# A change to a kernel

A Trainium2 kernel in raw Bass. Each change is traced through the code before it is run; then its result is given, and at the end why.

## The inputs

From the reference program:

~~~python
kernel_name = 'mk_cond_seq_d1_seqx_r4_8a4a62'
~~~

The reference program's inputs, by name, type and shape:

~~~text
x: float32 [16, 256, 256]
cond_1024: float32 [16, 256]
L0_cond_adaln_mamba_w: float32 [256, 768]
L0_cond_adaln_mamba_b: float32 [768]
L0_cond_adaln_mlp_w: float32 [256, 768]
L0_cond_adaln_mlp_b: float32 [768]
L0_cond_mlp_w1: float32 [256, 512]
L0_cond_mlp_w2: float32 [256, 512]
L0_cond_mlp_w3: float32 [512, 256]
L0_cond_fwd_in_w: float32 [256, 1024]
L0_cond_fwd_xproj_w: float32 [512, 640]
L0_cond_fwd_dt_bias: float32 [512]
L0_cond_fwd_A_log: float32 [512, 64]
L0_cond_fwd_D: float32 [512]
L0_cond_fwd_out_w: float32 [512, 256]
L0_cond_bwd_in_w: float32 [256, 1024]
L0_cond_bwd_xproj_w: float32 [512, 640]
L0_cond_bwd_dt_bias: float32 [512]
L0_cond_bwd_A_log: float32 [512, 64]
L0_cond_bwd_D: float32 [512]
L0_cond_bwd_out_w: float32 [512, 256]
~~~

## The kernel

This version passes the check below. Parts that the changes do not touch are left out, as marked.

~~~python
import concourse.bass as bass
from concourse import mybir
from contextlib import ExitStack
fp32 = mybir.dt.float32
bf16 = mybir.dt.bfloat16
ALU = mybir.AluOpType
ACT = mybir.ActivationFunctionType
BATCH, SEQ, DM = 16, 256, 256
COND = 256
DI, DS = 512, 64
MLP = 512
EPS = 1e-5
P = 128
CB = 2
# ... lines 15 to 17 left out
MB = DM // P
CK = COND // P
JB = DI // P
DIRS = 2
PASSES = DIRS * CH
TC = 32
NCH = SEQ // TC
TT = 16
NTB = TC // TT
RT = 4
SPN = P // TT
STEPS = RT // 2 * SPN
SD = 2 * TT
QT = 4
QG = TC // QT
JP = NCH * STEPS
PAIRS = JP // 2
PW = DI + 2 * DS
# ... lines 36 to 40 left out
def identity_matrix(pool, tile, made, n):
    pool.memset(tile, 1.0).then_inc(made, 1)
    pool.wait_ge(made, n + 1)
    pool.affine_select(out=tile, in_=tile, compare_op=ALU.is_equal, fill=0.0, base=0,
                       pattern=[[-1, P]], channel_multiplier=1).then_inc(made, 1)
def main_phase(nc, x, cond, w_mod, b_mod, w_in, w_xp, dt_bias, a_log, mod, scr):
    ctx = ExitStack()
    with ctx:
# ... lines 49 to 54 left out
        NDA, NPR, NDD, NM, NDT = 4, 4, 5, 4, 3
        QR = P // RT
# ... lines 57 to 64 left out
        ac = sb("b_ac", [P, DIRS, SPN, DS])
        aw = sb("b_aw", [P, DIRS, SPN, CB, DS])
        bw = sb("b_bw", [P, 2, NTB, CB * DS])
        ur = sb("b_ur", [P, 2, NTB, P])
        dr = sb("b_dr", [P, 2, SPN, TC])
# ... lines 70 to 77 left out
        u0 = sb("b_u0", [P, 2, JB, SPN, TT])
        hs = sb("b_hs", [P, SPN, SD, TC, 2])
        cw = sb("b_cw", [P, 2, QT, QG * QR])
        ysb = sb("b_ysb", [P, 2, DI])
        win = sb("b_win", [P, MB, 2 * DI])
        wxp = sb("b_wxp", [P, JB, PW])
        dtb = sb("b_dtb", [P, DIRS, JB])
        xn = sb("b_xn", [P, TB, DM])
        stats = sb("b_stats", [P, TB, 6])
        mv = sb("b_mv", [P, TB, 2])
        rstd = sb("b_rstd", [P, TB])
        hT = sb("b_hT", [P, DIRS, MB, T])
        xs = sb("b_xs", [P, JB, T])
        th = sb("b_th", [P, 2, T])
        sd = sb("b_sd", [P, JB, T])
        pre = sb("b_pre", [P, 2, T])
        ey = sb("b_ey", [P, T])
        wy = sb("b_wy", [P, T])
        ln = sb("b_ln", [P, T])
        less = sb("b_less", [P, 1])
        us = sb("b_us", [P, 2, T])
        uT = sb("b_uT", [P, 2, TB, P])
        bc = sb("b_bc", [P, T])
        bt = sb("b_bt", [P, CB, TB // CB, CB, DS])
        early = hs[:, :, :, :, :].rearrange("p v d t k -> p (v d t k)")
        wmod = early[:, 0:2 * CK * 3 * DM].rearrange("p (m k n) -> p m k n", m=2, k=CK)
        condT = early[:, 4096:4096 + CK * BATCH].rearrange("p (k b) -> p k b", k=CK)
        bmod = early[:, 6144:6144 + NMOD]
        u = pb("b_u", [P, 2, 2, H])
# ... lines 107 to 112 stand in the diff
        a_loaded = sem("b_a_loaded")
        a_exp = sem("b_a_exp")
        a_done = sem("b_a_done")
        cleared = sem("b_cleared")
        u_loaded = [sem(f"b_u_loaded{n}") for n in range(2)]
        b_loaded = [sem(f"b_b_loaded{n}") for n in range(2)]
        d_loaded = [sem(f"b_d_loaded{n}") for n in range(2)]
        c_loaded = [sem(f"b_c_loaded{n}") for n in range(2)]
        f_loaded = [sem(f"b_f_loaded{n}") for n in range(2)]
        u0_made = sem("b_u0_made")
        hm_made = sem("b_hm_made")
        ud_made = sem("b_ud_made")
        dd_made = sem("b_dd_made")
        cw_made = sem("b_cw_made")
        u_done = [sem(f"b_u_done{n}") for n in range(RT)]
        e_done = [sem(f"b_e_done{n}") for n in range(RT)]
        exp_done = sem("b_exp_done")
        e0_done = sem("b_e0_done")
        hin_made = sem("b_hin_made")
        carried = sem("b_carried")
        scanned = sem("b_scanned")
        summed = sem("b_summed")
        y_read = sem("b_y_read")
        y_stored = [sem(f"b_y_stored{n}") for n in range(2)]
        mod_loaded = sem("b_mod_loaded")
        mod_ps = sem("b_mod_ps")
        mod_done = sem("b_mod_done")
        x_loaded = sem("b_x_loaded")
        win_loaded = sem("b_win_loaded")
        wxp_loaded = sem("b_wxp_loaded")
        dtb_loaded = sem("b_dtb_loaded")
        counted = sem("b_counted")
        summary = sem("b_summary")
        veps_made = sem("b_veps_made")
        root_ln = sem("b_root_ln")
        rstd_made = sem("b_rstd_made")
        xn_made = sem("b_xn_made")
        full = sem("b_full")
        freed = sem("b_freed")
        raised = sem("b_raised")
        silu_made = sem("b_silu_made")
        bent = sem("b_bent")
        logged = sem("b_logged")
        nd_made = sem("b_nd_made")
        dt_made = sem("b_dt_made")
        u_made = sem("b_u_made")
        xs_stored = [sem(f"b_xs_stored{n}") for n in range(JB)]
        sz_stored = [sem(f"b_sz_stored{n}") for n in range(JB)]
        dt_stored = [sem(f"b_dt_stored{n}") for n in range(JB)]
        ut_stored = [sem(f"b_ut_stored{n}") for n in range(2)]
        c_stored = sem("b_c_stored")
        b_stored = sem("b_b_stored")
        SCAN0, EXP0, DIAG0, CW0, Y0, CARRY0 = 32, 4, 16, 4, 1, 4
# ... lines 166 to 181 stand in the diff
        def first_job(q):
# ... lines 183 to 200 stand in the diff
            return at
        def share_banks():
            free_at, held_by = [-9.0] * NDT, [None] * NDT
            bank, before = {}, {}
            def give(what, until):
                n = min(range(NDT), key=lambda b: free_at[b])
                bank[what], before[what] = n, held_by[n]
                free_at[n], held_by[n] = until, what
            for slot in range(-2, PASSES * JP):
                for h in range(2):
                    if slot + 2 < PASSES * JP:
# ... lines 212 to 224 stand in the diff
            return p * (2 * JP) + (unit + 1 + EXP0)
        def carried_to(p, j):
            return p * CSTEPS + (j - STEPS + 1 + CARRY0)
        def hin_to(p, j):
            return p * CSTEPS + (j - STEPS + 1 + CARRY0)
        def loaded_to(p, c, dmas):
            return p * (NCH // 2 * dmas * 16) + (c // 2 + 1) * dmas * 16
        def place(j):
            c, k = divmod(j, STEPS)
            return c, k, k % 2, k // 2
        def wait_steps(n):
            for _ in range(n):
                yield
        with nc.Block() as block:
            @block.sync
            def _(sp):
                def load_x(c):
                    sp.dma_start(xn[:, :, :], x[c * CB:(c + 1) * CB, :, :].rearrange("b (h p) m -> p (b h) m", p=P)
                                 ).then_inc(x_loaded, 16)
                def load_win(q):
                    sp.dma_start(win[:, :, :], w_in[q % DIRS].rearrange("(k p) n -> p k n", p=P)).then_inc(win_loaded, 16)
                def load_wxp(q):
                    sp.dma_start(wxp[:, :, :], w_xp[q % DIRS].rearrange("(k p) n -> p k n", p=P)).then_inc(wxp_loaded, 16)
                def unit(q):
                    base = first_job(q)
                    def channels(what, j):
                        return scr[what][q, j * P:(j + 1) * P, :]
                    def put_xs(j):
                        hold(sp, sp_passed, silu_made, q * SILUS + j + 1)
                        sp.dma_start(channels("xs", j), xs[:, j, :]).then_inc(xs_stored[j], 16)
                    def put_sz(j):
                        hold(sp, sp_passed, silu_made, q * SILUS + JB + j + 1)
# ... lines 257 to 260 left out
                    def put_ut(j):
                        hold(sp, sp_passed, freed, base + UT_JOB[j] + 1)
# ... lines 263 to 275 left out
                    hold(sp, sp_passed, freed, base + BC_JOB[CB - 1] + 1)
# ... lines 277 to 280 left out
                    hold(sp, sp_passed, freed, base + BT_JOB + 1)
# ... lines 282 to 286 left out
                    if q + 1 < PASSES:
                        hold(sp, sp_passed, full, base + DT_JOB[JB - 1] + CB)
# ... lines 289 to 295 left out
                    if q + 1 < PASSES:
                        hold(sp, sp_passed, full, base + UNIT_JOBS)
# ... lines 298 to 300 left out
                def load(p, c):
# ... lines 302 to 306 left out
                    for r in range(RT):
                        for v in range(NTB):
                            sp.dma_start(ur[r * QR:(r + 1) * QR, n, v, :], rows[r][c][v]).then_inc(u_loaded[n], 16)
                    if not first:
                        hold(sp, sp_passed, dd_made, p * PAIRS + ((c - 2) * (STEPS // 2) + STEPS // 2 + DIAG0))
                    for r in range(RT):
                        blk = (r + RT // 2) % RT
                        rows = scr["dt"][p].rearrange("(k v e) (b t) -> k b e v t", k=JB, v=SPN, b=CB)[blk]
                        for b in range(CB):
                            sp.dma_start(dr[r * QR + b * TT:r * QR + (b + 1) * TT, n, :, :],
# ... lines 317 to 320 left out
                    for r in range(RT):
                        for v in range(NTB):
                            sp.dma_start(bw[r * QR:(r + 1) * QR, n, v, :], rows[c][v]).then_inc(b_loaded[n], 16)
# ... lines 324 to 327 left out
                    for b in range(CB):
                        half = slice(b * DS, (b + 1) * DS)
                        sp.dma_start(b0[half, n, :], first_b[b][c][0][half].unsqueeze(1),
                                     allow_slow_non_contiguous=True).then_inc(f_loaded[n], 16)
                        sp.dma_start(u0[half, n, :, :, :].rearrange("p k v d -> p (k v d)"),
                                     first_u[b][c][0:1].broadcast_to((DS, DI))).then_inc(f_loaded[n], 16)
# ... lines 334 to 337 left out
                def store(g):
                    hold(sp, sp_passed, y_read, 4 * (g + 1) + Y0)
# ... lines 340 to 353 left out
                for r in range(RT):
                    blk = (r + RT // 2) % RT
                    for d in range(DIRS):
                        for b in range(CB):
                            sp.dma_start(ac[r * QR + b * TT:r * QR + (b + 1) * TT, d, :, :],
# ... lines 359 to 387 left out
            def _(pool):
                identity_matrix(pool, ident[:], made, 0)
                for n in range(2):
                    pool.memset(cw[:, n, :, :], 0.0).then_inc(made, 1)
# ... lines 392 to 404 left out
                                            ALU.subtract, ALU.mult).then_inc(xn_made, 1)
                def times_sigmoid(q, i):
                    m = q * SILUS + i
                    dst = xs[:, i, :] if i < JB else sd[:, i - JB, :]
                    pool.wait_ge(raised, m + 1)
                    nc.gpsimd.tensor_tensor(dst, dst, th[:, i % 2, :], ALU.mult).then_inc(silu_made, 1)
                def difference(q, j):
                    m = q * JB + j
                    pool.wait_ge(logged, m + 1)
                    nc.gpsimd.tensor_tensor(ey[:, :], wy[:, :], ey[:, :], ALU.subtract).then_inc(nd_made, 1)
                def correction(q, j):
                    m = q * JB + j
                    pool.wait_ge(nd_made, 2 * m + 1)
                    nc.gpsimd.tensor_tensor(ln[:, :], ln[:, :], ey[:, :], ALU.subtract).then_inc(nd_made, 1)
                def sum_dt(q, j):
                    m = q * JB + j
                    pool.wait_ge(nd_made, 2 * m + 2)
                    if j == 0:
                        pool.wait_ge(sz_stored[j], (q + 1) * 16)
                    elif q:
                        pool.wait_ge(sz_stored[j], q * 16)
                    nc.gpsimd.tensor_tensor(sd[:, j, :], pre[:, m % 2, :], ln[:, :], ALU.add).then_inc(dt_made, 1)
                def times_x(q, j):
                    pool.wait_ge(dt_made, q * JB + j + 1)
                    if j >= 2:
                        pool.wait_ge(full, first_job(q) + UT_JOB[j - 2] + 1)
                    nc.gpsimd.tensor_tensor(us[:, j % 2, :], sd[:, j, :], xs[:, j, :], ALU.mult).then_inc(u_made, 1)
# ... lines 432 to 442 stand in the diff
                        if norm_next and j == 1:
                            variance(c)
                        elif norm_next and j >= 2:
                            normalise(c, 2 * j - 4)
                        yield from wait_steps(2)
                        correction(q, j)
                        yield from wait_steps(2)
                        if norm_next and j >= 2:
                            normalise(c, 2 * j - 3)
                        yield from wait_steps(2)
                        sum_dt(q, j)
                        yield from wait_steps(4)
# ... lines 455 to 461 stand in the diff
                variance(0)
                for t in range(TB):
                    normalise(0, t)
                for _ in unit(0):
                    pass
                pool.wait_ge(masked, 3)
                def turn_dt(p, i):
                    c, v = divmod(i, STEPS // 2)
                    if v == 0:
                        pool.wait_ge(d_loaded[c % 2], loaded_to(p, c, D_DMAS))
                    pool.wait_ge(scanned, scanned_to(p, 2 * (i - NDD) + 1))
                    nc.gpsimd.tensor_tensor(dd[:, (p * PAIRS + i) % NDD, :, :], dr[:, c % 2, v:v + 1, :].broadcast_to((P, TT, TC)),
                                            mask[:, :].unsqueeze(2).broadcast_to((P, TT, TC)), ALU.mult).then_inc(dd_made, 1)
                def turn_u(p, i):
                    c, v = divmod(i, STEPS // 2)
                    if v == 0:
                        pool.wait_ge(u_loaded[c % 2], loaded_to(p, c, U_DMAS))
                    pool.wait_ge(scanned, scanned_to(p, 2 * (i - NPR) + 1))
                    shape = (P, NTB, TT, TT)
                    nc.gpsimd.tensor_tensor(ud[:, i % NPR, :, :, :],
                                            ur[:, c % 2, :, v * TT:(v + 1) * TT].unsqueeze(3).broadcast_to(shape),
                                            mask[:, :].unsqueeze(1).unsqueeze(1).broadcast_to(shape), ALU.mult).then_inc(ud_made, 1)
                def spread_c(p, c):
                    n = c % 2
                    g = p * NCH + c
                    pool.wait_ge(c_loaded[n], loaded_to(p, c, C_DMAS))
                    if g >= 2:
                        pool.wait_ge(summed, QT * (2 * g - 2))
                    for b in range(CB):
                        first = b * QG
                        last = first + (QG - 1) * (QR + 1) + 1
                        nc.gpsimd.tensor_tensor(cw[:, n, :, first:last:QR + 1], cr[:, n, :, :],
                                                hmask[:, b:b + 1].unsqueeze(2).broadcast_to((P, QT, QG)), ALU.mult).then_inc(cw_made, 1)
                def first_inputs(p, c, k):
                    pool.wait_ge(f_loaded[c % 2], loaded_to(p, c, F_DMAS))
                    some = u0[:, c % 2, 2 * k:2 * k + 2, :, :].rearrange("p k v d -> p (k v d)")
                    nc.gpsimd.tensor_tensor(some, some, b0[:, c % 2, :].broadcast_to((P, DI // 2)), ALU.mult).then_inc(u0_made, 1)
                    if k:
                        pool.wait_ge(u0_made, 2 * (p * (NCH - 1) + c))
                def carry_in(p, j):
                    c, k, kp, v = place(j)
                    pool.wait_ge(e0_done, p * (2 * CSTEPS) + 2 * (j - STEPS + 1))
                    pool.wait_ge(scanned, scanned_to(p, j - STEPS))
                    nc.gpsimd.tensor_tensor(hm[:, j % NM, :, :].rearrange("p h d -> p (h d)"),
                                            e0[:, j % NM, :, :].rearrange("p h d -> p (h d)"),
                                            hs[:, v, :, TC - 1, kp], ALU.mult).then_inc(hm_made, 1)
                    pool.wait_ge(hm_made, p * CSTEPS + (j - STEPS + 1))
                    pool.wait_ge(carried, carried_to(p, j - NM))
                    nc.gpsimd.tensor_tensor(hin[:, j % NM, :, :], hm[:, j % NM, :, :],
                                            u0[:, c % 2, 2 * kp:2 * kp + 2, v, :], ALU.add).then_inc(hin_made, 1)
                def ahead(p, i, turn, last):
                    if i < PAIRS:
                        turn(p, i)
                    elif not last:
# ... lines 516 to 539 left out
            def _(act):
                act.sem_inc(exp_done, EXP0)
                act.sem_inc(y_read, Y0)
# ... lines 543 to 549 left out
                def modulate(c, k):
                    n = turn_job(c) + k
                    act.wait_ge(full, n + 1)
                    for d in range(DIRS):
                        for b in range(CB):
                            src = job_bank(n)[:, b * SEQ:(b + 1) * SEQ]
                            col = c * CB + b
                            last = nc.scalar.activation(hT[:, d, k, b * SEQ:(b + 1) * SEQ],
                                                        src if d == 0 else src[:, ::-1], ACT.Identity,
# ... lines 559 to 562 left out
                    last.then_inc(freed, 1)
                    yield
                def take_xz(q, i, b):
                    m = q * SILUS + i
                    n = first_job(q) + XZ_JOB[i] + b
                    cols = slice(b * SEQ, (b + 1) * SEQ)
# ... lines 569 to 572 left out
                    elif i > JB:
                        act.wait_ge(dt_stored[i - JB], (q + 1) * 16)
                    elif q:
                        act.wait_ge(dt_stored[0], q * 16)
                    dst = xs[:, i, :] if i < JB else sd[:, i - JB, :]
                    nc.scalar.activation(dst[:, cols], job_bank(n)[:, 0:SEQ], ACT.Copy, scale=0.5)
                    if m >= 2:
                        act.wait_ge(silu_made, m - 1)
                    nc.scalar.activation(th[:, i % 2, cols], job_bank(n)[:, 0:SEQ], ACT.Tanh, scale=0.5).then_inc(freed, 1)
                def plus_one(q, i):
                    act.wait_ge(freed, first_job(q) + XZ_JOB[i] + CB)
                    nc.scalar.activation(th[:, i % 2, :], th[:, i % 2, :], ACT.Identity, bias=1.0).then_inc(raised, 1)
                def take_dt(q, j, b):
                    m = q * JB + j
                    n = first_job(q) + DT_JOB[j] + b
                    cols = slice(b * SEQ, (b + 1) * SEQ)
# ... lines 589 to 594 left out
                    nc.scalar.activation(pre[:, m % 2, cols], job_bank(n)[:, 0:SEQ], ACT.Relu, bias=bias)
                    nc.scalar.activation(ey[:, cols], job_bank(n)[:, 0:SEQ], ACT.Abs, bias=bias).then_inc(freed, 1)
                def log_part(q, j):
                    m = q * JB + j
                    act.wait_ge(freed, first_job(q) + DT_JOB[j] + CB)
# ... lines 600 to 610 left out
                def take_ut(q, j):
                    n = first_job(q) + UT_JOB[j]
# ... lines 613 to 616 left out
                    nc.scalar.activation(uT[:, j % 2, :, :].rearrange("p t d -> p (t d)"), job_bank(n)[:, :],
                                         ACT.Copy).then_inc(freed, 1)
                def take_bc(q, b):
                    n = first_job(q) + BC_JOB[b]
# ... lines 621 to 623 left out
                    nc.scalar.activation(bc[:, b * SEQ:(b + 1) * SEQ], job_bank(n)[:, 0:SEQ], ACT.Copy).then_inc(freed, 1)
                def take_bt(q):
                    n = first_job(q) + BT_JOB
# ... lines 627 to 630 left out
                    for b in range(CB):
                        last = nc.scalar.activation(bt[:, b, :, b, :], job_bank(n)[:, b * half:(b + 1) * half]
                                                    .rearrange("p (t s) -> p t s", s=DS), ACT.Copy)
                    last.then_inc(freed, 1)
                def unit(q):
                    c = q // DIRS + 1
                    norm_next = q % DIRS == 1 and q + 1 < PASSES
                    nc.scalar.preload_act_table_set("exp_and_others")
                    for i in range(JB + 1):
                        take_xz(q, i, 0)
                        yield from wait_steps(2)
                        take_xz(q, i, 1)
                        yield
                        plus_one(q, i)
                        yield
                    yield from wait_steps(2)
                    for j in range(JB):
                        yield from wait_steps(2)
                        take_dt(q, j, 0)
                        yield from wait_steps(4)
                        take_dt(q, j, 1)
                        if j == 0:
                            nc.scalar.preload_act_table_set("natural_log_exp_and_others")
                        logs = log_part(q, j)
                        for _ in range(4):
                            yield
                            next(logs, None)
                        yield
                        if j >= 2:
                            take_ut(q, j - 2)
                        yield
                        if j < CB:
                            take_bc(q, j)
                        elif j == 2:
                            take_bt(q)
                        else:
                            take_ut(q, 2)
                        yield from wait_steps(2)
                        if norm_next and j == 1:
                            root(c)
                        yield from wait_steps(2)
                    nc.scalar.preload_act_table_set("exp_and_others")
                    for i in range(JB + 1, SILUS):
                        take_xz(q, i, 0)
                        yield from wait_steps(2)
                        take_xz(q, i, 1)
# ... lines 677 to 687 stand in the diff
                        for k in range(MB):
                            yield from modulate(c, k)
                            yield from wait_steps(2)
                act.wait_ge(made, 6)
                act.wait_ge(dtb_loaded, 16 * DIRS)
                root(0)
                act.wait_ge(mod_done, 1)
                for k in range(MB):
                    for _ in modulate(0, k):
                        pass
                for _ in unit(0):
                    pass
                act.wait_ge(a_loaded, 16 * RT * DIRS * CB)
                nc.scalar.activation(ac[:, :, :, :], ac[:, :, :, :], ACT.Exp).then_inc(a_exp, 1)
                act.wait_ge(cleared, 1)
                def decay(p, j):
                    c, k, kp, v = place(j)
                    act.wait_ge(scanned, scanned_to(p, j - NDA))
                    if c:
                        act.wait_ge(hin_made, hin_to(p, j - NM))
                    for h in range(2):
                        src = e[bank_of["e", 2 * (p * JP + j) + h]][:, :].rearrange("p (d t) -> p d t", t=TC)
                        act.wait_ge(e_done[2 * (1 - kp) + h], p * (JP // 2) + (j // 2 + 1))
                        if c:
                            nc.scalar.activation(e0[:, j % NM, h, :], src[:, :, 0], ACT.Exp).then_inc(e0_done, 1)
                        nc.scalar.activation(dA[:, j % NDA, h, :, 1:TC], src[:, :, 1:TC], ACT.Exp).then_inc(exp_done, 1)
                def read_y(half):
                    g, f = divmod(half, 2)
                    act.wait_ge(summed, QT * (half + 1))
                    if g >= 2:
# ... lines 718 to 726 stand in the diff
                    for h in range(2):
                        act.wait_ge(u_done[2 * kp + h], p * (JP // 2) + (j // 2 + 1))
                    nc.scalar.activation(u[:, j % 2, :, 0:H:TC], hin[:, j % NM, :, :], ACT.Copy).then_inc(carried, 1)
                def one_pass(p, last, side):
                    for j in range(JP):
                        half = (p * JP + j) // HALF
                        if j >= STEPS:
                            put_carry(p, j)
                        if j + 2 < JP:
                            decay(p, j + 2)
                        elif not last:
                            decay(p + 1, j + 2 - JP)
                        if j % HALF == 0 and half >= 2:
                            read_y(half - 2)
                        next(side, None)
                decay(0, 0)
                decay(0, 1)
                for p in range(PASSES):
                    one_pass(p, p == PASSES - 1, unit(p + 1) if p + 1 < PASSES else wait_steps(0))
                read_y(HALVES - 2)
                read_y(HALVES - 1)
            @block.vector
            def _(dve):
                dve.sem_inc(scanned, SCAN0)
                def statistics(c, t):
                    dve.wait_ge(x_loaded, (c + 1) * 16)
                    if c:
# ... lines 754 to 784 left out
                def scan(p, j):
                    c, k, kp, v = place(j)
# ... lines 787 to 790 left out
                    for h in range(2):
                        dve.wait_ge(u_done[2 * kp + h], p * (JP // 2) + (j // 2 + 1))
                    if c:
                        dve.wait_ge(carried, carried_to(p, j))
                    nc.vector.tensor_tensor_scan(hs[:, v, :, :, kp].rearrange("p d t -> p (d t)"),
                                                 dA[:, j % NDA, :, :, :].rearrange("p h d t -> p (h d t)"),
                                                 u[:, j % 2, :, :].rearrange("p h n -> p (h n)"), 0.0,
                                                 ALU.mult, ALU.add).then_inc(scanned, 1)
                for p in range(PASSES):
                    c = p // DIRS + 1
                    norm_next = p % DIRS == 0 and c < CH
                    for j in range(JP):
                        if norm_next and j in STAT_AT:
                            statistics(c, STAT_AT[j])
                        if norm_next and j in AGGR_AT:
                            aggregate(c, AGGR_AT[j])
                        scan(p, j)
            @block.tensor
            def _(pe):
                pe.wait_ge(mod_loaded, 16 * (CK + 4))
                for m in range(2):
                    for n in range(3 * MB):
                        col = (m * 3 * MB + n) * BATCH
                        for k in range(CK):
                            last = nc.tensor.matmul(u[:, 0, 0, col:col + BATCH], wmod[:, m, k, n * P:(n + 1) * P],
                                                    condT[:, k, :], start=(k == 0), stop=(k == CK - 1))
                last.then_inc(mod_ps, 1)
                pe.wait_ge(made, 6)
                def free_bank(what):
                    kind, n = what
                    if kind == "e":
                        pe.wait_ge(exp_done, exped_to(0, n))
                    else:
# ... lines 824 to 830 stand in the diff
                    n = turn_job(c) + k
                    bank_free(n)
                    pe.wait_ge(xn_made, c * TB + TB)
                    for t in range(TB):
                        last = nc.tensor.transpose(job_bank(n)[:, t * P:(t + 1) * P], xn[:, t, k * P:(k + 1) * P], ident[:])
                    last.then_inc(full, 1)
                def project_xz(q, i, b):
                    n = first_job(q) + XZ_JOB[i] + b
                    bank_free(n)
                    for k in range(MB):
                        last = nc.tensor.matmul(job_bank(n)[:, 0:SEQ], win[:, k, i * P:(i + 1) * P],
                                                hT[:, q % DIRS, k, b * SEQ:(b + 1) * SEQ], start=(k == 0), stop=(k == MB - 1))
                    last.then_inc(full, 1)
                def project(n, cols, b, gap):
                    bank_free(n)
                    for k in range(JB):
                        ins = nc.tensor.matmul(job_bank(n)[:, 0:SEQ], wxp[:, k, cols], xs[:, k, b * SEQ:(b + 1) * SEQ],
                                               start=(k == 0), stop=(k == JB - 1))
                        if k == 1:
                            yield from wait_steps(gap)
                    ins.then_inc(full, 1)
                def project_dt(q, j, b):
                    if j == 0 and b == 0:
                        pe.wait_ge(wxp_loaded, (q + 1) * 16)
                        pe.wait_ge(silu_made, q * SILUS + JB)
                    yield from project(first_job(q) + DT_JOB[j] + b, slice(j * P, (j + 1) * P), b, DT_SPAN - 1)
                def project_bc(q, b):
                    yield from project(first_job(q) + BC_JOB[b], slice(DI, PW), b, BC_SPAN - 1)
                def turn_b(q):
                    n = first_job(q) + BT_JOB
                    bank_free(n)
                    pe.wait_ge(freed, first_job(q) + BC_JOB[CB - 1] + 1)
                    for t in range(TB):
                        last = nc.tensor.transpose(job_bank(n)[:, t * DS:(t + 1) * DS], bc[0:DS, t * P:(t + 1) * P],
                                                   ident[0:DS, 0:DS])
                    last.then_inc(full, 1)
                def turn_inputs(q, j):
                    n = first_job(q) + UT_JOB[j]
                    bank_free(n)
                    pe.wait_ge(u_made, q * JB + j + 1)
                    for t in range(TB):
                        last = nc.tensor.transpose(job_bank(n)[:, t * P:(t + 1) * P], us[:, j % 2, t * P:(t + 1) * P], ident[:])
                    last.then_inc(full, 1)
                def unit(q):
                    pe.wait_ge(win_loaded, (q + 1) * 16)
                    pe.wait_ge(freed, turn_job(q // DIRS) + MB)
                    for i in range(JB + 1):
                        for b in range(CB):
                            project_xz(q, i, b)
                            yield from wait_steps(2)
                    yield from wait_steps(2)
                    for j in range(JB):
                        yield from project_dt(q, j, 0)
                        yield from wait_steps(2)
                        yield from project_dt(q, j, 1)
                        yield from wait_steps(4)
                        if j < CB:
                            yield from project_bc(q, j)
                        elif j == 2:
                            turn_inputs(q, 0)
                            yield from wait_steps(2)
                            turn_b(q)
                        else:
                            turn_inputs(q, 1)
                            yield from wait_steps(2)
                            turn_inputs(q, 2)
                        yield from wait_steps(4)
                    for i in range(JB + 1, SILUS):
                        project_xz(q, i, 0)
# ... lines 900 to 910 stand in the diff
                        for k in range(MB):
                            turn_x(q // DIRS + 1, k)
                            yield from wait_steps(4)
                for k in range(MB):
                    turn_x(0, k)
                for _ in unit(0):
                    pass
                pe.wait_ge(freed, first_job(1))
                pe.wait_ge(mod_done, 1)
                pe.wait_ge(a_done, CB)
                def row(r):
                    return slice(r * QR, (r + 1) * QR)
                def inject(p, j, h, tb):
                    c, k, kp, v = place(j)
                    r = 2 * kp + h
                    dst = u[:, j % 2, h, :].rearrange("p (d w t) -> p d w t", w=NTB, t=TT)
                    ins = nc.tensor.matmul(dst[:, :, tb, :], bw[row(r), c % 2, tb, :], ud[row(r), j // 2 % NPR, tb, :, :],
                                           start=(tb == 0), stop=(tb == NTB - 1), tile_position=(r * QR, 0),
                                           skip_group_check=True)
                    if tb == NTB - 1:
                        ins.then_inc(u_done[r], 1)
                def exponent(p, j, h):
                    c, k, kp, v = place(j)
                    r = 2 * (1 - kp) + h
                    what = ("e", 2 * (p * JP + j) + h)
                    if bank_before[what]:
                        free_bank(bank_before[what])
                    nc.tensor.matmul(e[bank_of[what]][:, :], aw[row(r), p % DIRS, v, :, :].rearrange("p b s -> p (b s)"),
                                     dd[row(r), (p * PAIRS + j // 2) % NDD, :, :].rearrange("p d t -> p (d t)"),
                                     start=True, stop=True, tile_position=(r * QR, 0), skip_group_check=True
                                     ).then_inc(e_done[r], 1)
                def diagonals_ready(p, j):
                    if j % 2 == 0:
                        pe.wait_ge(dd_made, p * PAIRS + (j // 2 + 1 + DIAG0))
# ... lines 945 to 957 stand in the diff
                        if g == QG - 1:
                            ins.then_inc(summed, 1)
                def step(p, j, last):
                    c, k, kp, v = place(j)
                    half = (p * JP + j) // HALF
                    then = (p, j + 2) if j + 2 < JP else None if last else (p + 1, j + 2 - JP)
                    if then:
                        diagonals_ready(*then)
                    if k == 0:
                        pe.wait_ge(b_loaded[c % 2], loaded_to(p, c, B_DMAS))
                    if j % 2 == 0:
                        pe.wait_ge(ud_made, p * PAIRS + (j // 2 + 1 + DIAG0))
                    pe.wait_ge(scanned, scanned_to(p, j - 2))
                    for tb in range(NTB):
                        for h in range(2):
                            inject(p, j, h, tb)
                    if then:
                        for h in range(2):
                            exponent(*then, h)
                    if k % 2 and half:
                        add_up(half - 1, k % HALF - 1)
                        add_up(half - 1, k % HALF)
                def one_pass(p, last, side):
                    for j in range(JP):
                        step(p, j, last)
                        next(side, None)
                for j in range(2):
# ... lines 985 to 991 left out
def output_phase(nc, x, w_out, w1, w2, w3, d_skip, mod, scr, out):
    ctx = ExitStack()
    with ctx:
# ... lines 995 to 1007 left out
        yt = sb("c_yt", [P, DIRS, TB, DI])
# ... lines 1009 to 1025 left out
        bank = [ctx.enter_context(nc.psum_tensor(f"c_bank{n}", [P, T], fp32)) for n in range(8)]
# ... lines 1027 to 1064 left out
        with nc.Block() as block:
# ... lines 1066 to 1074 left out
            def _(sp):
                def load_y(f, d):
# ... lines 1077 to 1081 left out
                    for dst, src in ((xs, scr["xs"]), (sz, scr["sz"])):
                        sp.dma_start(dst[:, d, :, :], src[bass.ds(f * DIRS + d, 1), :, :]
# ... lines 1084 to 1094 left out
                for dst, src in ((w1s, w1), (w2s, w2), (w3s, w3)):
                    sp.dma_start(dst[:, :, :], src.rearrange("(k p) n -> p k n", p=P)).then_inc(mlp_loaded, 16)
# ... lines 1097 to 1104 left out
            def _(pe):
# ... lines 1106 to 1133 left out
                def over_channels(src, n):
                    for m in range(MB):
                        last = nc.tensor.matmul(bank[front_bank[n]][:, :], mean_w[:], src[:, m, :],
# ... lines 1137 to 1190 left out
            def _(act):
                def copy_of(f):
                    for m in range(MB):
                        act.wait_ge(front_full, front_job(f, XT - MB + m))
                        last = nc.scalar.activation(of[:, m, :], bank[front_bank[OF + m]][:, :], ACT.Copy)
# ... lines 1196 to 1205 left out
                def keep_x1(f):
                    act.wait_ge(x1_done, f + 1)
                    nc.scalar.activation(x1_held[:, :, :], x1[:, :, :], ACT.Copy).then_inc(x1_kept, 1)
                def store(b):
                    act.wait_ge(stored, (b + 1) * 16)
                    for e in range(2):
                        act.wait_ge(back_full, back_job(b, OUT + e))
                        nc.scalar.activation(ot[:, 2 * e:2 * e + 2, :],
                                             bank[back_bank[OUT + e]][:, :].rearrange("p (t m) -> p t m", t=2),
                                             ACT.Copy).then_inc(copied, 1)
# ... lines 1216 to 1239 left out
            def _(dve):
                LINKS = 3
                chain = [0]
                def link(ins, f):
                    chain[0] += 1
                    ins.then_inc(order, 1)
# ... lines 1246 to 1333 left out
def build(nc, a, out):
    scr = {k: nc.dram_tensor("scratch_" + k, [PASSES, DI, T], fp32).ap() for k in ("xs", "sz", "dt")}
    scr["ut"] = nc.dram_tensor("scratch_ut", [PASSES, T, DI], fp32).ap()
    scr["y"] = nc.dram_tensor("scratch_y", [PASSES * NCH, P, DI], fp32).ap()
    scr["b"] = nc.dram_tensor("scratch_b", [PASSES, T, CB * DS], fp32).ap()
    scr["c"] = nc.dram_tensor("scratch_c", [PASSES, DS, T], fp32).ap()
    both = lambda name: [a[f"L0_cond_{d}_{name}"] for d in ("fwd", "bwd")]
# ... lines 1341 to 1361 left out
~~~

## The check

Each version is built for the chip and then run in the instruction-level simulator with its race detector on. The run must end, and the outputs must be finite and agree with the reference within bounds. A version can fail by a data race, a semaphore race, a deadlock, NaN or inf, wrong values, a read of memory that it has not written, or a refusal by the build. The simulator fills memory that was never written with NaN and refuses most reads of bytes that still belong to an earlier tile.

## Change 1, to the kernel above

~~~diff
--- before.py
+++ after.py
@@ -107,6 +107,7 @@
         e = [pb(f"b_ex{n}", [P, H]) for n in range(NDT)]
         y = pb("b_y", [P, DI])
         first_banks = e + [y]
+        z = y[:, DI // 2:DI]
         sp_passed = sem("b_sp_passed")
         made = sem("b_made")
         masked = sem("b_masked")
@@ -166,16 +167,14 @@
         U_DMAS, B_DMAS, D_DMAS, C_DMAS, F_DMAS = RT * NTB, RT * NTB, RT * CB, CB, 2 * CB
         CSTEPS = JP - STEPS
         SILUS = 2 * JB
-        XZ_JOB = (0, 2, 4, 6, 8, 24, 27, 29)
+        XZ_JOB = (0, 2, 4, 6, 8, 24, 26, 29)
         DT_JOB = (10, 13, 16, 20)
         BC_JOB = (12, 15)
-        UT_JOB = (18, 22, 23, 26)
+        UT_JOB = (18, 22, 23, 28)
+        WIDE = set(UT_JOB)
         BT_JOB, UNIT_JOBS = 19, 31
-        XZ_SLOT = ((0, 2), (4, 6), (8, 10), (12, 14), (16, 18), (86, 88), (98, 100), (104, 106))
-        DT_SLOT, DT_SPAN = (22, 38, 54, 70), 3
-        BC_SLOT, BC_SPAN = (32, 48), 3
-        UT_SLOT, UT_SPAN = (64, 80, 82, 96), (2, 2, 1, 1)
-        BT_SLOT = 66
+        DT_SPAN, BC_SPAN = 3, 3
+        UT_SLOT, UT_SPAN = (64, 80, 82, 102), (2, 2, 1, 1)
         TURN_SLOT = (112, 116)
         STAT_AT = {32: 0, 34: 1, 36: 2, 38: 3}
         AGGR_AT = {40: 0, 42: 1, 44: 2, 46: 3}
@@ -183,18 +182,13 @@
             return MB + q * UNIT_JOBS + q // DIRS * MB
         def turn_job(c):
             return first_job(c * DIRS) - MB
-        def job_slots(q):
+        def is_wide(n):
+            m = (n - MB) % (DIRS * UNIT_JOBS + MB)
+            return m >= DIRS * UNIT_JOBS or m % UNIT_JOBS in WIDE
+        def wide_slots(q):
             base, at = first_job(q), {}
-            for i in range(SILUS):
-                for b in range(CB):
-                    at[XZ_SLOT[i][b]] = (base + XZ_JOB[i] + b, 1)
             for j in range(JB):
-                for b in range(CB):
-                    at[DT_SLOT[j] + 4 * b] = (base + DT_JOB[j] + b, DT_SPAN)
                 at[UT_SLOT[j]] = (base + UT_JOB[j], UT_SPAN[j])
-            for b in range(CB):
-                at[BC_SLOT[b]] = (base + BC_JOB[b], BC_SPAN)
-            at[BT_SLOT] = (base + BT_JOB, 1)
             if q % DIRS and q + 1 < PASSES:
                 for k in range(MB):
                     at[TURN_SLOT[k]] = (turn_job(q // DIRS + 1) + k, 1)
@@ -212,13 +206,20 @@
                         give(("e", 2 * (slot + 2) + h), slot + 0.9 + 0.25 * h)
                 p, j = divmod(slot, JP)
                 if 0 <= p < PASSES - 1:
-                    n, slots = job_slots(p + 1).get(j, (None, 0))
+                    n, slots = wide_slots(p + 1).get(j, (None, 0))
                     if slots:
                         give(("job", n), slot + slots + 0.2)
             return bank, before
         bank_of, bank_before = share_banks()
+        def small_before(n):
+            n -= 1
+            while is_wide(n):
+                n -= 1
+            return n
         def job_bank(n):
-            return first_banks[n % 4] if n < first_job(1) else e[bank_of["job", n]]
+            if n < first_job(1):
+                return first_banks[n % 4][:, :]
+            return e[bank_of["job", n]][:, :] if is_wide(n) else z
         def scanned_to(p, j):
             return p * JP + (j + 1 + SCAN0)
         def exped_to(p, unit):
@@ -432,11 +433,12 @@
                 def unit(q):
                     c = q // DIRS + 1
                     norm_next = q % DIRS == 1 and q + 1 < PASSES
+                    yield
                     for i in range(JB + 1):
                         yield
                         times_sigmoid(q, i)
                         yield from wait_steps(3)
-                    yield from wait_steps(9)
+                    yield from wait_steps(10)
                     for j in range(JB):
                         difference(q, j)
                         yield from wait_steps(2)
@@ -455,7 +457,7 @@
                         times_x(q, j)
                         yield from wait_steps(4 if j + 1 < JB else 2)
                     times_sigmoid(q, JB + 1)
-                    yield from wait_steps(7)
+                    yield from wait_steps(8)
                     times_sigmoid(q, JB + 2)
                     yield from wait_steps(6)
                     times_sigmoid(q, JB + 3)
@@ -677,11 +679,11 @@
                         yield
                         plus_one(q, i)
                         if i == JB + 1:
-                            yield from wait_steps(7)
+                            yield from wait_steps(9)
+                        elif i == JB + 2:
+                            yield
                             take_ut(q, 3)
                             yield from wait_steps(2)
-                        elif i == JB + 2:
-                            yield from wait_steps(3)
                         else:
                             yield from wait_steps(5)
                     if norm_next:
@@ -718,9 +720,9 @@
                         act.wait_ge(y_stored[g % 2], g // 2 * 16)
                     mine = slice(f * (SPN // 2), (f + 1) * (SPN // 2))
                     dst = ysb[:, g % 2, :].rearrange("p (k h v d) -> p k v h d", k=2, h=2, v=SPN)
-                    src = y[:, :].rearrange("p (v h d k) -> p k v h d", k=2, h=2, v=SPN)
+                    src = y[:, 0:DI // 2].rearrange("p (v h d k) -> p k v h d", k=2, h=2, v=SPN // 2)
                     for kp in range(2):
-                        nc.scalar.activation(dst[:, kp, mine], src[:, kp, mine], ACT.Copy).then_inc(y_read, 1)
+                        nc.scalar.activation(dst[:, kp, mine], src[:, kp], ACT.Copy).then_inc(y_read, 1)
                 def put_carry(p, j):
                     c, k, kp, v = place(j)
                     act.wait_ge(hin_made, hin_to(p, j))
@@ -824,7 +826,10 @@
                         pe.wait_ge(freed, n + 1)
                 def bank_free(n):
                     if n >= first_job(1):
-                        free_bank(bank_before["job", n])
+                        if is_wide(n):
+                            free_bank(bank_before["job", n])
+                        else:
+                            pe.wait_ge(freed, small_before(n) + 1)
                     elif n >= 4:
                         pe.wait_ge(freed, n - 3)
                 def turn_x(c, k):
@@ -900,11 +905,11 @@
                         yield from wait_steps(2)
                         project_xz(q, i, 1)
                         if i == JB + 1:
-                            yield from wait_steps(8)
+                            yield from wait_steps(10)
+                        elif i == JB + 2:
+                            yield from wait_steps(2)
                             turn_inputs(q, 3)
                             yield from wait_steps(2)
-                        elif i == JB + 2:
-                            yield from wait_steps(4)
                         else:
                             yield from wait_steps(6)
                     if q % DIRS and q + 1 < PASSES:
@@ -945,13 +950,12 @@
                 def add_up(half, g):
                     G, f = divmod(half, 2)
                     n = G % 2
-                    cols = slice(f * (DI // 2), (f + 1) * (DI // 2))
                     if g == 0:
                         pe.wait_ge(cw_made, CB * (G + 1) + CW0)
                         pe.wait_ge(scanned, HALF * (half + 1) + SCAN0)
                         pe.wait_ge(y_read, 2 * half + Y0)
                     for q in range(QT):
-                        ins = nc.tensor.matmul(y[q * QR:(q + 1) * QR, cols], cw[:, n, q, g * QR:(g + 1) * QR],
+                        ins = nc.tensor.matmul(y[q * QR:(q + 1) * QR, 0:DI // 2], cw[:, n, q, g * QR:(g + 1) * QR],
                                                hs[:, f * (SPN // 2):(f + 1) * (SPN // 2), :, q * QG + g, :],
                                                start=(g == 0), stop=(g == QG - 1),
                                                tile_position=(0, q * QR), skip_group_check=True)
~~~

### Trace

1. Hunks, in order.
- `z = y[:, DI // 2:DI]`: a new name for fp32 columns 256 to 511 of PSUM tensor `b_y`.
- Job tables: XZ job 27 becomes 26, UT job 26 becomes 28, and the UT slot moves from 96 to 102. The small-job slot tables go.
- `is_wide` and `wide_slots`: only transposes of u and x still take `e` banks.
- `small_before` and `job_bank`: small jobs (xz, dt, bc, bt) from `first_job(1)` on use `z`.
- Pool `unit`: one more lead yield, and waits 9 to 10 and 7 to 8.
- ACT `unit`: `take_ut(q, 3)` moves after i = JB+2.
- `read_y`: the source is now `y[:, 0:DI // 2]` for both halves.
- `bank_free`: small jobs wait `freed` for the preceding small job.
- PE `unit`: `turn_inputs(q, 3)` moves likewise.
- `add_up`: both halves write y columns 0:256.

2. Numbering of jobs. MB = 2 and UNIT_JOBS = 31, so first_job(0) = 2, first_job(1) = 33, turn_job(1) = 64 and first_job(2) = 66. In a unit, xz takes 0 to 9, 24, 25, 26, 27, 29, 30; dt takes 10, 11, 13, 14, 16, 17, 20, 21; bc takes 12, 15; bt takes 19; ut takes 18, 22, 23, 28. That is 31 distinct numbers. `is_wide(64)`: m = 62, and `m >= 62` is true. `is_wide(66)`: m = 64 % 64 = 0, not wide. `is_wide(32)`: m = 30, not wide. The classification is right.

3. Do PE and ACT produce jobs in the same order at the tail? PE: i=5 at slots 86 and 88, ten waits, i=6 at 98 and 100, two waits, ut3 at 102, two waits, i=7 at 104 and 106, then six to 112. ACT: 86, 88, 89 for `plus_one`, nine waits to 98, 100, 101, one yield to 102 for `take_ut`, two to 104, then 106, 107, five waits to 112. Both match UT_SLOT 102 and TURN_SLOT 112. No counter comes out of order, so `full` and `freed` still count by job.

4. Reuse of z bytes by consecutive small jobs. Job 33 waits `freed` at `small_before(33) + 1` = 33, and job 34 waits 34. Job 52 (bt, 33+19) looks back past 51 (ut0, wide) to job 50 and waits 51. ACT's `freed` increments rise in job order, so a later small job cannot overwrite z before the last one has been read. Between small jobs the columns are ordered. This says nothing yet about the other half of the bank.

5. Widths. Projections write `[:, 0:SEQ]` = 256 columns, which z has. `turn_b` writes TB*DS = 4*64 = 256 columns. `turn_inputs` and `turn_x` use 512 columns and are wide. The new `src` shape is v 4 × h 2 × d 16 × k 2 = 256, and `src[:, kp]` gives 4, 2, 16, matching `dst[:, kp, mine]`. Shapes are legal.

6. Reuse of y columns 0:256 by successive halves. `pe.wait_ge(y_read, 2 * half + Y0)`: each `read_y` adds two, so half 1 needs 1 + 2, meaning half 0 is read. Overwriting the same columns is safe, and that wait serialised the whole bank between add_up and read_y.

7. Which bank holds y and z? `y = pb("b_y", [P, DI])` is 512 fp32 = 2 KiB, one bank. So z shares bank and all four quadrants with the running y sums. Before, after first_job(1), only add_up and read_y used that bank. What orders ACT's reads of z against PE's add_up writes?

HALF is defined in omitted lines. `add_up(half - 1, k % HALF - 1)` must cover g = 0 to QG-1 = 7 and STEPS is 16, so HALF is 8. Pass 0: step 8 has k = 8 and does not add. After it PE issues `next(side)`: unit(1), slot 8, `project_xz(1, 2, 0)`, job 37, into z, with `full` at 38. Step 9 follows on PE: k is odd and half = 1, so add_up(0, 0) and add_up(0, 1) write y[:, 0:256]. Their waits are `cw_made`, `scanned >= HALF + SCAN0` and `y_read >= Y0`, and step 9 itself waits `scanned_to(p, 7)`, `ud_made` and `dd_made`. None waits `freed` for job 37.

8. Could an indirect chain close it? ACT at slot 8 runs put_carry(8) if j ≥ 16 (it does not), decay(0, 10), then `take_xz(1, 2, 0)`, which reads z twice and increments `freed`. PE step 9 needs scans through 7, whose exponents come from decay up to 7, issued on ACT at slots before 8. `exponent` for step 11 waits for an `e` bank's former holder, exp counts of an earlier or equal unit. Even decay(10) comes before take_xz in ACT's queue, so its `exp_done` proves nothing about the read. Pool's `ud_made` and `dd_made` depend on scans and loads. No printed wait puts the z read before the add_up write. PE write and ACT read can thus touch one bank and quadrant together, which the Trainium skill's PSUM page calls PSUM_COLLISION, even on disjoint columns.

9. The same in the other direction: at slot 16 ACT calls `read_y(0)` on y[:, 0:256], while PE after step 16 issues `project_xz(1, 4, 0)` into z waiting only `freed` of the preceding small job. `y_read` is waited only at g == 0 in step 17. This pair is unordered too.

10. Written bits. add_up for one half runs over steps 9, 11, 13, 15 with `start=(g == 0)`. Between steps 9 and 11, slot 10 issues `project_xz(1, 2, 1)` with `start=(k == 0)`. The skill's PSUM page says a first matmul clears bits over the whole 2 KiB bank in the quadrants written, here all four. Then add_up(0, 2) with start False overwrites y and loses g = 0, 1. Steps 13 and 15 suffer the same from slots 12 and 14. So the sums would be wrong even without a collision. Conversely, `project_dt` splits its group over two slots, and an add_up(…, 0) between would clear its bits.

11. Remaining waits: Pool's extra yields only delay `times_sigmoid`. `take_xz` waits `silu_made, m - 1`, and PE's moved `turn_inputs(q, 3)` still waits `u_made`. No cycle appears in the printed lines.

12. Weighing. Two faults stem from z in y's bank: unordered PE and ACT access to one bank, first at slot 8 against step 9, and lost partial sums from slot 10 on. The bank conflict is met earlier, and a race detector would stop on it before outputs are compared. If only overlapping bytes were tracked, wrong values would be what remains. The forecast is a race on the PSUM bank.

Verdict before the run: it fails with a data race (chance of passing: 5 in 100).

### Result

The version failed with a data race.

~~~text
PsumBankConflict: PSUM bank conflict (core 0): PE WRITE(b_y) and the earlier Activation READ(b_y) both use PSUM bank 7, partitions 0-31, and nothing orders them: the earlier instruction is Activation instruction #124 and engine PE is only synchronized with Activation instructions through #122.
Prior Instruction I-23829 : ACT Activation wait:S[b_xs_stored2]>=16 out=[dt.float32@b_xs_set+1024:[[2048, 128], [1, 256]]] in=[dt.float32@b_y_set+256:[[512, 128], [1, 256]], 0, 0.5, 0] func=ActivationFunctionType.Copy 
Current Instruction I-61264 :  PE Matmult wait:S[b_y_read]>=1 out=[dt.float32@b_y_set:[[512, 32], [1, 256]]] in=[dt.float32@b_hs_set:[[16384, 128], [64, 128], [1, 2]], dt.float32@b_cw_set:[[2048, 128], [1, 32]]] start_tensor_calc=True stop_tensor_calc=False tile_size=(128, 32) tile_position=(0, 0) 
~~~

## Trying a fix

Step 7: `xs_stored2` with input `b_y_set+256` is `take_xz(1, 2, 0)`, instruction #124; `y_read>=1` marks `add_up(0, 0)`, synchronized only through #122. Waits alone leave step 10's cleared bits, so `z` needs another bank: `e[2]`, withdrawn from `share_banks`, whose two remaining banks keep the rotation.

~~~diff
--- before.py
+++ after.py
@@ -108,5 +108,5 @@
         y = pb("b_y", [P, DI])
         first_banks = e + [y]
-        z = y[:, DI // 2:DI]
+        z = e[NDT - 1][:, :]
         sp_passed = sem("b_sp_passed")
         made = sem("b_made")
@@ -195,8 +195,8 @@
             return at
         def share_banks():
-            free_at, held_by = [-9.0] * NDT, [None] * NDT
+            free_at, held_by = [-9.0] * (NDT - 1), [None] * (NDT - 1)
             bank, before = {}, {}
             def give(what, until):
-                n = min(range(NDT), key=lambda b: free_at[b])
+                n = min(range(NDT - 1), key=lambda b: free_at[b])
                 bank[what], before[what] = n, held_by[n]
                 free_at[n], held_by[n] = until, what
~~~

After `unit(0)`, `y` serves only the sums and `z` only small jobs, ordered by `freed`; neither clears the other's bits. The risk is deadlock with two `e` banks. When ut0 holds one over slots 64 and 65, both exponents of step 65 use the other; the second waits for `decay(67)`'s first half, which needs nothing later. Step 66 waits for slot 65's `take_ut`. Left-out SP order around the moved ut3 remains uncertain, but passing is likely. Chance of passing: 83 in 100.

The patched version deadlocked.

~~~text
DeadlockException: Deadlock detected!
simulate(): machine quiescent with 13 timeline(s) still parked — deadlock:
  Core 0: ACT waits for PE, PE waits for ACT.
  The program has branches, so an instruction said to be still to come may never run.
  Core 0: ACT is stuck at I-25265 (Activation, kernel.py:714): b_e_done1 (Sem127) is 57 and must be >= 58. PE I-62884 (Matmult, kernel.py:943) would add 1, but PE is stuck at it; 966 more instructions would add to it.
  Core 0: PE is stuck at I-62884 (Matmult, kernel.py:943): b_freed (Sem153) is 64 and must be >= 65. ACT I-25268 (Activation, kernel.py:559) would add 1, but comes 3 instructions after I-25265, where ACT is stuck; 447 more instructions would add to it.
[cut]
~~~

### A second try, on top of the first

The bank conflict is gone, and pass 0 runs to slot 113: the first cause holds, but its patch exposed a span that is too short for two banks. `b_e_done1` at 58 is `exponent(0, 115, 1)`, issued in step 113. It waits for `b_freed` 65, the end of job `turn_job(1)` = 64, placed at slot 112 with span 1. ACT is still in slot 113's `decay(0, 115)`, before `modulate`'s last activation. PE repeats turns every four slots; `modulate`'s final yield and two waits give three, so its left-out lines likely yield once more, putting `freed` in slot 113. A repair must therefore let the job hold its bank for two slots; the other wide spans match their `take_ut` slots.

~~~diff
--- before.py
+++ after.py
@@ -192,5 +192,5 @@
             if q % DIRS and q + 1 < PASSES:
                 for k in range(MB):
-                    at[TURN_SLOT[k]] = (turn_job(q // DIRS + 1) + k, 1)
+                    at[TURN_SLOT[k]] = (turn_job(q // DIRS + 1) + k, 2)
             return at
         def share_banks():
~~~

With span 2, job 64 holds its bank until 114.2. Both exponents of step 113 then take the other bank, free at 113.15 and 113.9; the second waits only for `decay(115)`'s first half. Step 114 takes the turn bank after slot 113's `freed`. Job 65 at slot 116 repeats this. Later passes use the same slots, but had not run yet, so a late deadlock or wrong values remain possible; passing is likely. Chance of passing: 88 in 100.

The patched version passed the check.

The run passed: three edits move `z` to `e[2]`, and the fourth clears the deadlock that they brought. It cures the fault but gives up sharing `y`'s bank and the rotation's third `e` bank; when a wide job holds one for two slots, both exponents of the second slot's step share the other. "must therefore" is too strong: retiming was untried. So is "needs another bank": moving the small jobs outside the open sums, with waits, was untried too. `modulate`'s extra yield was inferred, since its lines are left out. The patched version was not run on a chip.

## Why change 1 failed

The deciding rule, on the Trainium skill's PSUM page, is that two engines conflict by bank and quadrant; disjoint columns do not separate them. Before the change, later small jobs took `e` banks and waited through `bank_before`, while `summed` and `y_read` ordered the two users of y's bank.

The second fault has its own rule: a matmul that reuses a bank waits for the last read of it, so that read must not stand in its queue behind an activation that needs the matmul. Here the planned span decides which matmul gets the bank next; a span that ends before the reader's slot is a risk, and with two banks it closed the cycle. The turn jobs' span of 1 is older than the change and passed with three banks in the rotation.

A chip would be harmed by the first fault: an overlap in time raises `PSUM_COLLISION` and can return wrong data. The cleared bits would spoil sums whatever the timing (not run).

The trace in hindsight. The trace reached the real cause: steps 7 and 8 decided it, with the exact pair that the message prints.

Step 7 is false in one detail: it says step 9 waits "`ud_made` and `dd_made`". The waits on both stand under `if j % 2 == 0`, for steps 9 and 11 here, so step 9 makes neither; the verdict stands.

Step 10 gives an example that never occurs: "`project_dt` splits its group over two slots, and an add_up(…, 0) between would clear its bits". The g = 0 calls fall in steps 9, 17, 25, 33, 41, 49 and so on, and after pass 0 also in step 1. The dt groups run 22-24, 26-28, 38-40, 42-44, 54-56, 58-60, 70-72 and 74-76, so none contains one. The bc groups at 32-34 and 48-50 do, at steps 33 and 49.

Step 11 is false in one detail: Pool's extra yields do not only delay `times_sigmoid`. The lead yield and the wait of 10 come before `difference`, so they delay `difference` to `times_x` as well; the verdict stands.

HALF = 8 was inferred from printed lines, since its definition is left out. The lost sums of step 10 were not run. The patched version has neither the bank conflict nor the lost sums, since no later job shares y's bank.

To carry over. When a change moves matmul jobs into unused columns of a PSUM bank that is in use, check that accesses of different engines to one bank and quadrant are ordered, whatever their columns, and that no `start=True` on that bank and quadrant falls between the matmuls of another group accumulating there. When a repair takes a bank out of a rotation, recheck every planned span against the slot in which the reader frees the bank.
